# A change to a kernel

A Trainium2 kernel in Tile. Each change is traced through the code before it is run; then its result is given, and at the end why.

## The inputs

From the reference program:

~~~python
kernel_name = 'mk_conv_preact_d4_conv_nchw64_d0df46'
~~~

The reference program's inputs, by name, type and shape:

~~~text
x: float32 [4, 64, 256, 256]
L0_conv_w_in: float32 [384, 64]
L0_conv_w_dw: float32 [384, 1, 3, 3]
L0_conv_fft_filter: float32 [384, 1, 1, 8, 5]
L0_conv_w_out: float32 [64, 192]
L1_conv_kernel: float32 [64, 64, 3, 3]
L2_conv_core: float32 [64, 64, 1, 1]
L2_conv_periphery: float32 [8]
L2_conv_threshold: float32 [1]
L2_conv_scale: float32 [1]
L3_conv_weights1: float32 [64, 64, 16, 16, 2]
L3_conv_weights2: float32 [64, 64, 16, 16, 2]
~~~

## The kernel

This version passes the check below. Parts that the changes do not touch are left out, as marked.

~~~python
from contextlib import ExitStack
from itertools import count
import numpy as np
import concourse.bass as bass
import concourse.tile as tile
from concourse import mybir
from concourse._compat import with_exitstack
F32 = mybir.dt.float32
U32 = mybir.dt.uint32
AF = mybir.ActivationFunctionType
ALU = mybir.AluOpType
PSUM = bass.MemoryType.PSUM
DRAM = bass.MemoryType.DRAM
C = 64
HID = 192
PATCH = 8
# ... lines 17 to 19 left out
def _patch_kernel():
# ... lines 21 to 23 left out
    for kw in range(p // 2 + 1):
        edge = kw in (0, p // 2)
        for kh in range(p // 2 + 1 if edge else p):
# ... lines 27 to 31 left out
            rows.append(np.cos(ang).ravel())
            pick.append(sel.ravel())
            if not (edge and kh in (0, p // 2)):
                rows.append(np.sin(ang).ravel())
                pick.append(sel.ravel())
    fwd = np.array(rows)
    inv = np.linalg.inv(fwd)
    base = np.einsum("dr,r,rf->fdr", inv, fwd[:, 0], np.array(pick)).sum(-1).reshape(-1, p, p)
    i = np.arange(-p + 1, p + 2) % p
    return base[:, i[:, None], i[None, :]].reshape(base.shape[0], -1)
def _fno_dft(H, W):
    m = MODES
    kh = np.concatenate([np.arange(m), np.arange(-m, 0)])
# ... lines 45 to 49 left out
    ew = np.stack([np.concatenate([cw, -sw], 1), np.concatenate([sw, cw], 1)], 1)
# ... lines 51 to 54 left out
    iw = np.concatenate([ck * cw.T, -ck * sw.T], 0)
    return eh, ew, ei, np.concatenate([iw] * 4, 0)
def _constants(H, W):
# ... lines 58 to 63 left out
    half = np.arange(128) // C
    ones = half[:, None] == half[None, :]
    g32 = (np.arange(128) % 32) // (C // GROUPS)
    avg32 = (g32[:, None] == g32[None, :]) / np.sum(g32 == 0)
    chan = np.arange(128) % C
    sel32 = np.stack([np.arange(128)[:, None] + 32 * k == chan[None, :] for k in range(2)], 1)
    sel32[32:] = False
    out = {
        "c_ident": np.eye(128), "c_avg32": avg32, "c_sel32": sel32, "c_kext": _patch_kernel(), "c_avg": avg, "c_avgp": avgp, "c_avgx": avgx,
        "c_ones": ones, "c_eh": eh, "c_ew": ew, "c_ei": ei, "c_iw": iw,
    }
    return {k: np.ascontiguousarray(v, dtype=np.float32) for k, v in out.items()}
def _layouts(i):
    turn = np.arange(HID).reshape(-1, 2, 2).transpose(1, 0, 2).reshape(2, 3, 32)
# ... lines 78 to 84 stand in the diff
        "w_in": a["L0_conv_w_in"][by_block].T,
        "w_dw": a["L0_conv_w_dw"].reshape(2 * HID, 9)[order].reshape(3, 128, 9).transpose(1, 0, 2),
        "filt": a["L0_conv_fft_filter"].reshape(2 * HID, 40)[order].T,
        "w_out": a["L0_conv_w_out"].T[by_class],
        "k3": a["L1_conv_kernel"].transpose(1, 2, 3, 0),
        "core": a["L2_conv_core"].reshape(C, C).T,
        "peri": np.broadcast_to(a["L2_conv_periphery"], (128, 8)),
        "thr": np.broadcast_to(a["L2_conv_threshold"], (128, 1)),
        "scl": np.broadcast_to(a["L2_conv_scale"], (128, 1)),
        "wf": np.stack([a["L3_conv_weights1"], a["L3_conv_weights2"]])
# ... lines 95 to 98 left out
class _Net:
    def __init__(self, ctx, tc, a):
        self.tc, self.nc, self.a = tc, tc.nc, a
        self.B, _, self.H, self.W = a["x"].shape
        nc = self.nc
        cp = self.cp = ctx.enter_context(tc.tile_pool(name="const", bufs=1))
# ... lines 105 to 111 left out
        self.norms = []
# ... lines 113 to 124 left out
    def slot(self, k, name):
        return self.slots.tile([128, 11, self.W + 2], F32, tag=f"y{k}", name=name)
    def next_norms(self):
        for parts in list(self.norms):
            if next(parts, self) is self:
                self.norms.remove(parts)
    def stats_tile(self, name, n):
        return self.sp.tile([128, 72, 6], F32, tag="bst", name=name)[:, 0:n]
    def group_norm(self, *args):
        for _ in self.group_norm_parts(*args):
            pass
    def sums_parts(self, n, b, acc, c, size):
# ... lines 137 to 146 left out
        return self.group_norm_parts(n, b, aggregate)
    def group_norm_parts(self, n, b, bst, avg=None):
        same, moved = avg or (self.avg, self.avg)
        nc, sp = self.nc, self.sp
        mv = sp.tile([128, 2], F32, tag="mv", name=f"mv{n}_{b}")
        if callable(bst):
            bst(mv)
        else:
            nc.vector.bn_aggr(mv, bst.rearrange("p n s -> p (n s)"))
        yield
        ps = self.small(f"gn{n}_{b}")
        nc.tensor.matmul(ps[:, 0:1], same, mv[:, 0:1], start=True, stop=True)
        if moved is not same:
            nc.tensor.matmul(ps[:, 1:2], moved, mv[:, 0:1], start=True, stop=True)
        gm = sp.tile([128, 1], F32, tag="gm", name=f"gm{n}_{b}")
        nc.vector.tensor_copy(gm, ps[:, 0:1])
        d = sp.tile([128, 1], F32, tag="gd", name=f"gd{n}_{b}")
        nc.vector.tensor_sub(d, mv[:, 0:1], gm)
        q = sp.tile([128, 1], F32, tag="gq", name=f"gq{n}_{b}")
        nc.vector.scalar_tensor_tensor(q, d, d, mv[:, 1:2], ALU.mult, ALU.add)
        if moved is not same:
            nc.vector.tensor_copy(gm, ps[:, 1:2])
        yield
        ps2 = self.small(f"gv{n}_{b}")
        nc.tensor.matmul(ps2[:, 0:1], moved, q, start=True, stop=True)
        v = sp.tile([128, 1], F32, tag="gv", name=f"gvs{n}_{b}")
        nc.vector.tensor_scalar(v, ps2[:, 0:1], EPS, None, ALU.add)
        r, nb = self.r[n][:, b : b + 1], self.nb[n][:, b : b + 1]
        nc.gpsimd.tensor_tensor(r, v, self.mhalf, ALU.pow)
        nc.vector.scalar_tensor_tensor(nb, gm, -1.0, r, ALU.mult, ALU.mult)
    def group_norm32_parts(self, n, b, bst):
        nc, sp, avg, sel = self.nc, self.sp, self.avg32, self.sel32
        mv = sp.tile([128, 2, 2], F32, tag="mv2", name=f"mv{n}_{b}")
        for k in range(2):
            nc.vector.bn_aggr(mv[:, k, :], bst[:, k].rearrange("p n s -> p (n s)"))
# ... lines 182 to 205 left out
    def normalize(self, dst, src, n, b, p0=0, p1=128):
        self.nc.scalar.activation(
            dst, src, AF.Identity, bias=self.nb[n][p0:p1, b : b + 1], scale=self.r[n][p0:p1, b : b + 1]
        )
    def layer0(self, dst):
        with ExitStack() as ctx:
            self._layer0(ctx, dst)
    def _layer0(self, ctx, dst):
        tc, nc, a, B, H, W = self.tc, self.nc, self.a, self.B, self.H, self.W
        pool = lambda name, bufs, **k: ctx.enter_context(tc.tile_pool(name=name, bufs=bufs, **k))
        pp = pool("l0p", 1, space=PSUM)
        turn = count()
        def banks(name):
            return pp.tile([128, 2, 512], F32, tag=f"p{next(turn) % 4}", name=name)
        self.small = lambda name: banks(name)[:, 0, :]
        P = PATCH
        HW2 = W // 2
        NP = H // P
        HC = W // P // 2 + 1
        CW = 2 * HC
        NJ = H // 8
        Q = 32
        NC = 112
        PB = HID // 4
        NR = 11
        L = CW * NR
        NG = PB // 4
        halves = [slice(0, C), slice(C, 128)]
        quarters = [slice(k * Q, (k + 1) * Q) for k in range(4)]
        blocks = [(b, i0) for b in range(B) for i0 in range(-1, NP, NR)]
        NB, NI = len(blocks), len(blocks) // B
        cp = pool("l0c", 1)
        p_xn, p_x = pool("l0xn", NR + 1), pool("l0x", 4)
# ... lines 239 to 245 stand in the diff
            n = 4 * W // 512
            for i in range(n):
                nc.vector.bn_stats(bst[:, k * n + i, :], tf[:, i * 512 : (i + 1) * 512])
        new_bst0 = lambda b: self.sp.tile([128, NJ * 4 * W // 512, 6], F32, tag="bst0", name=f"bst0_{b}")
        ctx_a = ExitStack()
        p_a = ctx_a.enter_context(tc.tile_pool(name="l0a", bufs=1))
        p_s = ctx_a.enter_context(tc.tile_pool(name="l0as", bufs=7))
        filt, kext = self.load("filt", p_a), self.load("c_kext", p_a)
        wdw = self.load("w_dw", p_a)
        tab = p_a.tile([128, 6, 5, 225], F32, name="tab")
        kx = p_a.tile([128, 17, 17], F32, name="kx")
        def tables(t):
# ... lines 258 to 260 left out
            at = lambda y, x: kx[:, y : y + 15, x : x + 15]
            for y in range(3):
                w = lambda x: wdw[:, t, 3 * y + x : 3 * y + x + 1]
                o = lambda c: tab[:, y, c].rearrange("p (u v) -> p u v", v=15)
                nc.vector.tensor_scalar(o(0), at(y, 0), w(0), None, ALU.mult)
                nc.vector.tensor_scalar(o(1), at(y, 2), w(2), None, ALU.mult)
                nc.vector.scalar_tensor_tensor(o(2), at(y, 1), w(1), o(0), ALU.mult, ALU.add)
                nc.vector.scalar_tensor_tensor(o(3), at(y, 1), w(1), o(1), ALU.mult, ALU.add)
                nc.vector.scalar_tensor_tensor(o(4), at(y, 2), w(2), o(2), ALU.mult, ALU.add)
# ... lines 270 to 273 left out
        ROWS = {"own": {6: 3, 7: 0}, "next": {6: 2, 7: 4}}
        COLS = {"own": {6: 2, 7: 0}, "next": {6: 1, 7: 3}}
        def pieces():
# ... lines 277 to 279 left out
            for base, rk, ck in ((32, "own", "own"), (96, "own", "next"), (112, "next", "own"), (140, "next", "next")):
                for r in (6, 7):
                    for q in (6, 7):
                        out.append(((ROWS[rk][r], COLS[ck][q]), r, q, 1, 1, base + 2 * (r - 6) + q - 6, 1))
                if rk == "own":
                    for q in (6, 7):
                        out.append(((5, COLS[ck][q]), 0, q, 6, 1, base + 4 + q - 6, 2))
                if ck == "own":
                    for r in (6, 7):
                        out.append(((ROWS[rk][r], 4), r, 0, 1, 6, base + 16 + 6 * (r - 6), 1))
            out.append(full(5, 2, 4, 32 + 28))
            return out
        def weights(t, copies):
            for hh in range(2):
                T = p_a.tile([128, 4, 8, NC + Q], F32, tag=f"T{hh}", name=f"T_{t}_{hh}")
                nc.gpsimd.memset(T[:, :, :, 116:128], 0.0)
                for k, ((yr, xc), r, q, rn, qn, col, step) in enumerate(pieces()):
                    tb = tab[:, yr, xc]
                    dims = [(-15, 4), (-1, 8)] + ([(15, rn)] if rn > 1 else []) + ([(1, qn)] if qn > 1 else [])
                    s = bass.AP(
                        tensor=tb.tensor, offset=tb.offset + (r + 7 - 4 * hh) * 15 + q + 7, ap=[tb.ap[0]] + dims
                    )
                    n = rn * qn
                    d = T[:, :, :, col : col + (n - 1) * step + 1 : step]
                    if n == 1:
                        d = d.rearrange("p a b c -> p a (b c)")
                    copies[k % len(copies)](d, s)
                for h in range(2):
# ... lines 308 to 317 stand in the diff
        wo6 = cp.tile([128, C], F32, name="wo6")
        rows_of = lambda p: [
            (blocks[p][0], blocks[p][1] + t) for t in range(NR + 1) if 0 <= blocks[p][1] + t < NP
        ]
        def load_x(row, p_x=p_x):
            b, i = row
            x0[row] = p_x.tile([128, P, HW2], F32, tag="x", name=f"x0_{b}_{i}")
            for s in range(2):
                nc.sync.dma_start(x0[row][halves[s]], a["x"][b, :, P * i : P * i + P, s * HW2 : (s + 1) * HW2])
        def normalize_x(row):
            b, i = row
            xn = xns[row] = p_xn.tile([128, HW2 // P, P, P], F32, tag="xn", name=f"xn_{b}_{i}")
            self.normalize(
                xn.rearrange("p m r w -> p r m w"), x0.pop(row).rearrange("p r (m w) -> p r m w", w=P), 0, b
            )
        E1, O1, O2, E2 = 0, HC, 1, HC
        def expand(p, kb, t):
            b, i0 = blocks[p]
            ps = [banks(f"psu_{p}_{kb}_{t}_{s}") for s in range(2)]
            xn = xns[b, i0 + t]
            lo, hi = halves
            pairs = t % 2 == 0
            for k in range(2):
                for m in range(4):
                    n, at = 2 * (4 * k + m), slice(2 * PB * m, 2 * PB * (m + 1))
                    for s in range(2):
                        if pairs:
                            nc.tensor.matmul(
                                ps[s][:, k, at], xn[halves[s], n : n + 2].rearrange("p n r w -> p (n r w)"),
                                win[halves[s], kb, 0 : 2 * PB], start=True, stop=True,
                            )
                            continue
                        for odd in range(2):
                            nc.tensor.matmul(
                                ps[s][halves[1 - odd], k, at], xn[halves[s], n + odd].rearrange("p r w -> p (r w)"),
                                win[halves[s], kb, PB * (1 - odd) : PB * (3 - odd)], start=True, stop=True,
                            )
            at = lambda h, o: u[h, :, t * CW + o : t * CW + o + 8].rearrange("p c (s m) -> p c s m", s=2)
            for s, copy in enumerate((nc.scalar.copy, nc.vector.tensor_copy)):
                v = ps[s][:, :, 0 : 8 * PB].rearrange("p s (m c) -> p c s m", m=4)
                if pairs:
                    for h, o, k, c in ((lo, O1, lo, 0), (hi, O2, lo, PB), (lo, E1 + 1, hi, 0), (hi, E2 + 1, hi, PB)):
                        copy(at(h, 8 * s + o), v[k, c : c + PB])
                    continue
                copy(at(slice(0, 128), 8 * s + 1), v[:, 0:PB])
                copy(at(hi, 8 * s + E2 + 1), v[lo, PB:])
                copy(at(lo, 8 * s + O1), v[hi, PB:])
        def load_w(j):
# ... lines 366 to 374 stand in the diff
            v = u[halves[h], c]
            o, step = (((E1, O1 - E1), (O1, E1 + 1 - O1)), ((E2, O2 - E2), (O2, E2 + 1 - O2)))[h][right]
            return bass.AP(
                tensor=v.tensor, offset=v.offset + down * CW + o, ap=[v.ap[0], [CW, NR], [step, 2], [1, HC]]
            )
        def convolve(p, kb, g):
            ps = [banks(f"pc_{p}_{kb}_{g}_{k}") for k in range(2)]
            G = NG * kb + g
            w = wl[p * (HID // 8) + G // 2]
            out = lambda lo, m, k, h: ps[k][lo : lo + m, h, 0:L].rearrange("p (i x j) -> p i x j", i=NR, x=2)
            for k in range(2):
# ... lines 386 to 392 stand in the diff
                for k in range(2):
                    for c in range(2):
# ... lines 395 to 401 stand in the diff
            h = p_h.tile([128, 2, L], F32, tag="h", name=f"h_{p}_{kb}_{g}")
            for k in range(2):
                nc.scalar.activation(h[:, k], ps[k][:, 0, 0:L], AF.Gelu)
                nc.vector.tensor_mul(h[:, k], h[:, k], ps[k][:, 1, 0:L])
# ... lines 406 to 504 stand in the diff
                nc.sync.dma_start(t[halves[s]], src_t[b, :, j, s])
        def next_stats(b, j):
            if b not in bst0s:
                bst0s[b] = new_bst0(b)
            input_stats(st.pop((b, j)), j, bst0s[b])
            if j == NJ - 1:
                self.norms.append(self.group_norm_parts(0, b, bst0s.pop(b)))
        ordered = tc.manual_schedule(
            engines={
                mybir.EngineType.PE, mybir.EngineType.DVE, mybir.EngineType.Activation, mybir.EngineType.SP
            }
        )
        with ordered:
# ... lines 518 to 520 left out
            parts = {}
            def first_stats(k):
                if k >= NJ:
                    return
                t = parts[k] = p_s.tile([128, 4, W], F32, tag="x", name=f"st_{k}")
                nc.sync.dma_start(t.rearrange("p r w -> p (r w)"), flat[:, 4 * W * k : 4 * W * (k + 1)])
            for s in range(2):
                nc.sync.dma_start(win[halves[s]], a["w_in"].rearrange("c (k n) -> c k n", k=4))
                nc.sync.dma_start(wo6[halves[s]], a["w_out"][128:HID])
            nc.sync.dma_start(wo1, a["w_out"][0:128])
# ... lines 531 to 533 left out
            for k in range(NJ):
# ... lines 535 to 537 left out
                input_stats(parts.pop(k), k, bst0)
                first_stats(k + 7)
            rows = rows_of(0)
            for row in rows[:7]:
                load_x(row, p_s)
            for row in rows[7:11]:
                load_x(row)
            for j in range(3):
                load_w(j)
            self.group_norm(0, 0, bst0, avgs)
            for k, row in enumerate(rows):
# ... lines 549 to 555 stand in the diff
            sources = [[p_1, p_6, p_r]]
            rows_u = u[:, :, 0 : (NR + 1) * CW].rearrange("p c (t w) -> p c t w", w=CW)
            lo, hi = halves
            nc.gpsimd.memset(rows_u[lo, :, :, E1], 0.0)
            nc.gpsimd.memset(rows_u[lo, :, :, O1 + HC - 1], 0.0)
            nc.gpsimd.memset(rows_u[hi, :, :, 0], 0.0)
# ... lines 562 to 584 stand in the diff
                b, i0 = blocks[p]
                rows = rows_of(p)
                after = rows_of(p + 1) if p + 1 < NB else []
                fresh = [row for row in after if row not in xns]
                for t in (0, NR):
                    if not 0 <= i0 + t < NP:
                        nc.gpsimd.memset(rows_u[:, :, t], 0.0)
                nk = [] if b + 1 >= B else list(range(p % NI * NJ // NI, (p % NI + 1) * NJ // NI))
                loaded = []
                for kb in range(4):
# ... lines 595 to 600 stand in the diff
                            load_w(p * (HID // 8) + G // 2 + 3)
                        convolve(p, kb, g)
                        if g < NG - 1:
# ... lines 604 to 609 stand in the diff
                                    for k in loaded[: 1 if nk else 2]:
                                        next_stats(b + 1, loaded.pop(0))
                                if nk:
                                    k = nk.pop(0)
                                    load_stats(b + 1, k)
                                    loaded.append(k)
                            if kb == 2 and g == NG - 1:
                                for row in fresh[:4]:
                                    load_x(row)
                        elif 0 <= g - 1 < len(fresh):
# ... lines 620 to 623 left out
                for row in rows:
                    if row not in after:
                        xns.pop(row)
    def layer1(self, src, dst):
        with ExitStack() as ctx:
            self._layer1(ctx, src, dst)
    def _layer1(self, ctx, src, dst):
        tc, nc, a, B, H, W = self.tc, self.nc, self.a, self.B, self.H, self.W
# ... lines 632 to 635 left out
        turn = count()
        def pair(name):
            return pp.tile([128, 2, 512], F32, tag=f"p{next(turn) % 4}", name=name)
# ... lines 639 to 641 left out
        halves = [slice(0, C), slice(C, 128)]
        xns = [self.slot(2, f"xn1_{k}")[:, 0:10] for k in range(2)]
# ... lines 644 to 646 left out
        NI = len(its)
        xt, ts, ms, sums, outs, acc, folded = ({} for _ in range(7))
        def load(n):
            if n >= NI:
                return
            b, r0 = its[n]
            x = xt[n] = self.slot(n % 2, f"x1_{n}")[:, 0:10, 0:W]
            for s in range(2):
                top = r0 + 8 * s - 1
                i0, i1 = max(0, -top), min(10, H - top)
                nc.sync.dma_start(x[halves[s], i0:i1], src[b][:, top + i0 : top + i1, :])
# ... lines 658 to 660 left out
        for s in range(2):
            nc.sync.dma_start(wk[halves[s]], a["k3"])
        gs = [wk[:, 0]] + [cp.tile([128, 3, C], F32, name=f"wg{k}") for k in range(2)] + [wk[:, 2]]
        side = cp.tile([128, 3, C], F32, name="wside")
        nc.vector.tensor_add(side, wk[:, 0], wk[:, 2])
        for g, op in ((gs[1], nc.vector.tensor_add), (gs[2], nc.vector.tensor_sub)):
            op(g, side, wk[:, 1])
            nc.vector.tensor_scalar(g, g, 0.5, None, ALU.mult)
        half = cp.tile([128, C], F32, name="half")
        for s in range(2):
            nc.vector.tensor_scalar(half[halves[s]], self.ident[halves[s], halves[s]], 0.5, None, ALU.mult)
        junk = cp.tile([128, 2, 4, W], F32, name="junk")
        def fold(b):
# ... lines 674 to 678 left out
            nc.vector.scalar_tensor_tensor(w[:, 0], half, t[:, 0:1], gs[1][:, 1], ALU.mult, ALU.add)
            nc.vector.tensor_scalar(w[:, 1], half, t[:, 0:1], None, ALU.mult)
            nc.vector.tensor_sub(w[:, 1], gs[2][:, 1], w[:, 1])
            folded[b] = t[:, 1:2], w
        def normalize(n):
            if n >= NI:
                return
            b, r0 = its[n]
            x, xn = xt.pop(n), xns[n % 2]
            i0, i1 = 0, 10
            if r0 == 0:
                i0 = 1
# ... lines 691 to 697 left out
            self.normalize(xn[:, i0:i1, 1:W1], x[:, i0:i1], 1, b)
        def transform(n, *which):
            if n >= NI:
# ... lines 701 to 713 left out
        def product(n, i):
            m = ms[n, i] = pair(f"m{i}_{n}")
            w = [gs[i][:, dx] for dx in range(3)]
            if i in (1, 2):
                w[1] = folded[its[n][0]][1][:, i - 1]
            for dx in range(3):
                for s in range(2):
                    for j in range(2):
                        nc.tensor.matmul(
                            rows2(m)[halves[j], s], w[dx][halves[s]],
                            ts[n][halves[s], i, 2 * j : 2 * j + 2, dx : dx + W],
                            start=(dx == 0), stop=(dx == 2),
                        )
        def fetch(n):
            t = sums[n, 1] = p_s.tile([128, 2, 512], F32, tag="s1", name=f"s1_{n}")
            nc.scalar.activation(t, ms.pop((n, 1)), AF.Identity, bias=folded[its[n][0]][0])
        def middle(n):
            m1, m2 = sums.pop((n, 1)), ms.pop((n, 2))
# ... lines 732 to 734 left out
        def result(n, i):
# ... lines 736 to 738 left out
            nc.vector.tensor_add(
                outs[n][:, :, r : r + 3 : 2], rows2(ms.pop((n, i))), rows2(sums.pop((n, i)))
            )
        def finish(n):
# ... lines 743 to 745 left out
            o = outs.pop(n)
# ... lines 747 to 754 left out
            v = dst[b][:, r0 : r0 + 16, :].rearrange("c (s j r) w -> j c s r w", s=2, j=2)
            for j in range(2):
                nc.gpsimd.dma_start(v[j], o[halves[j]])
            if r0 + 16 == H:
                self.norms.append(self.sums_parts(2, b, acc.pop(b), acc.pop(("c", b)), H * W // 2))
# ... lines 760 to 763 left out
        ):
# ... lines 765 to 767 left out
            for n in range(NI):
# ... lines 769 to 782 left out
                ts.pop(n)
            finish(NI - 1)
    def layer2(self, src, dst):
        with ExitStack() as ctx:
            self._layer2(ctx, src, dst)
    def _layer2(self, ctx, src, dst):
        tc, nc, a, B, H, W = self.tc, self.nc, self.a, self.B, self.H, self.W
        pool = lambda name, bufs, **k: ctx.enter_context(tc.tile_pool(name=name, bufs=bufs, **k))
        cp, p_q = pool("l2c", 1), pool("l2q", 5)
        p_z, p_m, p_s, p_r = pool("l2z", 1), pool("l2m", 2), pool("l2s", 4), pool("l2r", 3)
        p_d, pp = pool("l2d", 1), pool("l2p", 1, space=PSUM)
        turn = count()
        def pair(name):
            return pp.tile([128, 2, 512], F32, tag=f"p{next(turn) % 4}", name=name)
        self.small = lambda name: pair(name)[:, 0, :]
        rows2 = lambda t: t.rearrange("p z (r w) -> p z r w", r=2)
        Q = 32
        W1 = W + 1
        halves = [slice(0, C), slice(C, 128)]
        quarters = [slice(k * Q, (k + 1) * Q) for k in range(4)]
        z = p_z.tile([128, 2, 10, W + 2], F32, name="z")
        its = [(b, r0) for b in range(B) for r0 in range(0, H, 32)]
        NI = len(its)
        xt, xn, rt, q, masks, sels, po, bst = ({} for _ in range(8))
        def load(n, g, s, ins=None):
            if n >= NI:
                return
            b, r0 = its[n]
            if s == 0:
                xt[n, g] = self.slot(((2 * n + g) % 3) % 2, f"x2_{n}_{g}")[:, 0:10, 0:W]
            top = r0 + 16 * g + 8 * s - 1
            i0, i1 = max(0, -top), min(10, H - top)
            d = nc.sync.dma_start(xt[n, g][halves[s], i0:i1], src[b][:, top + i0 : top + i1, :])
# ... lines 816 to 820 left out
        xns = [self.slot(k, f"xn2_{i}")[:, 0:10] for i, k in enumerate((2, 2, 1))]
        for t in xns + [z[:, 0], z[:, 1]]:
            nc.gpsimd.memset(t[:, :, 0 : W + 2 : W1], 0.0)
        ones = cp.tile([128, Q], F32, name="ones")
# ... lines 825 to 829 left out
        for s in range(2):
            nc.sync.dma_start(wc[halves[s]], a["core"])
        eye = cp.tile([128, Q], F32, name="eye2")
        nc.vector.tensor_copy(eye, self.ident[:, 0:Q])
        for k in range(1, 4):
            nc.vector.tensor_add(eye, eye, self.ident[:, k * Q : (k + 1) * Q])
        wp = cp.tile([128, 8, Q], F32, name="wp")
# ... lines 837 to 844 left out
        def load_r(n, h, g, ins=None):
            if n >= NI:
                return
            if g == 0:
                rt[n, h] = p_r.tile([128, 2, 2, 2 * W], F32, tag="r", name=f"r2_{n}_{h}")
            for j in range(4):
                d = nc.sync.dma_start(rt[n, h][quarters[j], g], outer(src, n, h, j)[:, g])
                if ins:
                    self.after(d, ins)
        def normalize(n, g):
            if n >= NI:
                return
            b, r0 = its[n]
            x = xt.pop((n, g))
            t = xn[n, g] = xns[(2 * n + g) % 3]
            i0, i1 = 0, 10
            if r0 == 0 and g == 0:
                i0 = 1
# ... lines 863 to 868 left out
            self.normalize(t[:, i0:i1, 1:W1], x[:, i0:i1], 2, b)
        def differ(n, g, k):
            if n >= NI:
                return
            t = xn[n, g]
            rows, cols, p0, p1 = (
# ... lines 875 to 881 left out
            nc.vector.tensor_sub(d, p0, p1)
            nc.scalar.activation(d, d, AF.Square)
        parts = ((0, 0, 1), (0, 0, 0), (1, 1, 0), (1, 0, 0), (2, 1, 1), (2, 0, 0), (3, 1, 0), (3, 0, 1))
        def divergence(n, g, loads={}):
            if n >= NI:
                return
            ps = rows2(pair(f"div_{n}_{g}"))
            for m, (k, r, o) in enumerate(parts):
                for h in range(2):
                    for j in range(4):
                        ins = nc.tensor.matmul(
                            ps[quarters[j], h], ones[halves[h]],
                            q[n, g, k][halves[h], r + 2 * j : r + 2 * j + 2, o : o + W],
                            start=(m == 0), stop=(m == 7), tile_position=(h * C, j * Q),
                        )
                for f, args in loads.get(m, ()):
                    f(*args, ins)
            for k in range(4):
                del q[n, g, k]
            po["d", n, g] = ps
        def compare(n, g, *steps):
            if n >= NI:
                return
            if "d" in steps:
                d = q["d", n, g] = p_d.tile([128, 2, 2 * W], F32, tag="d", name=f"d_{n}_{g}")
                nc.scalar.activation(rows2(d), po.pop(("d", n, g)), AF.Identity, bias=nthr)
            if "m" in steps:
                d = q.pop(("d", n, g))
                m = masks[n, g] = p_m.tile([128, 2, 2 * W], F32, tag=f"m{g}", name=f"m_{n}_{g}")
                nc.vector.tensor_scalar(m, d, scl, 0.0, ALU.mult, ALU.is_gt)
        def convolve(n):
            if n >= NI:
                return
            for k in range(5):
                ps = rows2(pair(f"psz_{n}_{k}"))
                for h in range(2):
                    for g in range(2):
                        nc.tensor.matmul(
                            ps[halves[g], h], wc[halves[h]], xn[n, g][halves[h], 2 * k : 2 * k + 2, 1:W1],
                            start=True, stop=True, tile_position=(h * C, g * C),
                        )
                nc.scalar.copy(z[:, :, 2 * k : 2 * k + 2, 1:W1], ps)
        def tap(ps, w, n, h, dy, dx, **flags):
            for g in range(2):
                for k in range(2):
                    i = 2 * g + k
                    for j in range(4):
                        ins = nc.tensor.matmul(
                            rows2(ps[g])[quarters[j], k], w[quarters[i]],
                            z[quarters[i], h, 2 * j + dy : 2 * j + dy + 2, dx : dx + W],
                            tile_position=(i * Q, j * Q), **flags,
# ... lines 933 to 940 left out
        def periphery(n, h, loads={}):
            ps = po["o", n, h] = [pair(f"one_{n}_{h}_{g}") for g in range(2)]
            for k, (dy, dx) in enumerate(taps):
                ins = tap(ps, wp[:, k], n, h, dy, dx, start=(k == 0), stop=(k == 7))
                for f, args in loads.get(k, ()):
                    f(*args, ins)
        def select(n, h):
            ps = po.pop(("o", n, h))
# ... lines 949 to 951 left out
        def add_residual(n, h):
            for g in range(2):
                r = rt[n, h][:, g]
                nc.vector.tensor_add(r, r, sels.pop((n, h, g)))
            for j in range(4):
                for g in range(2):
                    nc.gpsimd.dma_start(outer(dst, n, h, j)[:, g], rt[n, h][quarters[j], g])
        def statistics(n, h, *gs):
            b, r0 = its[n]
            if b not in bst:
                bst[b] = self.stats_tile(f"bst3_{b}", H // 4).rearrange("p (k n) s -> p k n s", k=2)
            r = rt[n, h]
            for g in gs:
                for k in range(2):
                    nc.vector.bn_stats(bst[b][:, k, r0 // 8 + 2 * g + h, :], r[:, g, k])
            if r0 + 32 == H and h == 1 and 1 in gs:
                self.norms.append(self.group_norm32_parts(3, b, bst.pop(b)))
# ... lines 969 to 972 left out
        ):
# ... lines 974 to 983 left out
            for g in range(2):
                load_r(0, 0, g)
                normalize(1, g)
            for n in range(NI):
# ... lines 988 to 999 left out
                periphery(n, 1, {0: [(load_r, (n, 1, 0))], 3: [(load_r, (n, 1, 1))]})
# ... lines 1001 to 1008 left out
                divergence(n + 1, 1, {1: [(load_r, (n + 1, 0, 0))], 5: [(load_r, (n + 1, 0, 1))]})
# ... lines 1010 to 1016 left out
                for h in range(2):
                    rt.pop((n, h))
                for g in range(2):
                    masks.pop((n, g), None)
                    xn.pop((n, g), None)
    def layer3(self, src, dst):
        with ExitStack() as ctx:
            self._layer3(ctx, src, dst)
    def _layer3(self, ctx, src, dst):
        tc, nc, a, B, H, W = self.tc, self.nc, self.a, self.B, self.H, self.W
        pool = lambda c, name, bufs, **k: c.enter_context(tc.tile_pool(name=name, bufs=bufs, **k))
        M = MODES
        NH, NW = H // 128, W // 128
        CC, NK = 4, 2
        NX, NY = 8, 5
        turn = count()
        def load(b, c0, name, x=None):
            if x is None:
                k = next(turn) % NX
                if k < 6:
                    x = self.slot(k % 3, name).rearrange("p r w -> p (r w)")[:, 0 : CC * NH * W]
# ... lines 1038 to 1040 left out
            nc.sync.dma_start(
                x.rearrange("p c n w -> p c (n w)"),
                src[b][c0 : c0 + CC].rearrange("c (p n) w -> p c (n w)", n=NH),
# ... lines 1044 to 1046 left out
        parts = [(B - 1, c0) for c0 in range(C - NX * CC, C, CC)]
        parts += [(b, c0) for b in (B - 1, *range(B - 1)) for c0 in range(0, C, CC) if (b, c0) not in parts]
        again, bigs = {}, []
        def load_again(i, pool=None):
            k, (b, c0) = (i - NX) % (NX + NY), parts[i]
            name, x = f"x4_{b}_{c0}", None
# ... lines 1053 to 1056 left out
            elif k < NY:
                x = pool.tile([128, CC, NH, W], F32, tag="x", name=name)
            again[i] = load(b, c0, name, x)
        first = {c0: load(0, c0, f"x3_0_{c0}") for c0 in range(0, NX * CC, CC)}
# ... lines 1061 to 1067 left out
        halves = [slice(0, C), slice(C, 128)]
        with ExitStack() as c2:
            p_w = pool(c2, "l3w", 2)
# ... lines 1071 to 1073 left out
            wts, xs = {}, {}
            self.small = lambda name: ps_m.tile([128, 512], F32, tag="m", name=name)
            def load_w(k0):
                wt = wts[k0] = p_w.tile([128, 2, NK, M * C], F32, tag="w", name=f"wt_{k0}")
                nc.sync.dma_start(wt, a["wf"][:, :, k0 : k0 + NK])
            NG = C // CC
            ahs, ms, xws = {}, {}, {}
            ah_of = lambda b, n: ahs[b][n].rearrange("p (s g k r) c -> p g r k s c", s=2, g=4, k=4)
            def along_h(b, c0):
                x = first.pop(c0, None) if b == 0 else None
                x = xs[b, c0] = x or load(b, c0, f"x3_{b}_{c0}")
                ps = ps_a.tile([128, 2, W], F32, tag="a", name=f"psa_{b}_{c0}")
                for n in range(NH):
                    for j in range(2):
                        nc.tensor.matmul(
                            ps[halves[j]], eh[:, n, :], x[:, 2 * j : 2 * j + 2, n, :],
# ... lines 1090 to 1109 left out
            def along_w(b):
                psx = ps_x.tile([128, 4, 128], F32, tag="x", name=f"psx_{b}")
                for n in range(NW):
                    for ri in range(2):
                        for g in range(4):
                            nc.tensor.matmul(
# ... lines 1116 to 1118 left out
                                tile_position=(0, 32 * g),
# ... lines 1120 to 1143 left out
            groups = [(b, c0) for b in range(B) for c0 in range(0, C, CC)]
# ... lines 1145 to 1163 left out
            for k0 in range(0, M, NK):
                if k0 + NK < M and k0 > 0:
                    load_w(k0 + NK)
                wt = wts[k0]
# ... lines 1168 to 1180 left out
        with ExitStack() as c2:
# ... lines 1182 to 1196 left out
            for i, (b, c0) in enumerate(parts):
# ... lines 1198 to 1206 left out
                for o0 in range(c0, c0 + CC, 4):
# ... lines 1208 to 1215 left out
                    for o in range(4):
                        q = slice(32 * o, 32 * o + 32)
                        psy = ps_y.tile([128, NH, W], F32, tag="y", name=f"psy3_{b}_{o0}_{o}")
                        for n in range(NH):
                            nc.tensor.matmul(
                                psy[:, n, :], z[q, n], iw[q, :], start=True, stop=True,
                                tile_position=(32 * o, 0),
# ... lines 1223 to 1236 left out
    net.slots = ctx.enter_context(tc.tile_pool(name="slot", bufs=2))
# ... lines 1238 to 1240 left out
def kernel(**inputs):
    import concourse.bacc as bacc
    from concourse.bass_utils import run_bass_kernel_spmd
    B, _, H, W = inputs["x"].shape
# ... lines 1245 to 1255 left out
~~~

## The check

Each version is built for the chip and then run in the instruction-level simulator with its race detector on. The run must end, and the outputs must be finite and agree with the reference within bounds. A version can fail by a data race, a semaphore race, a deadlock, NaN or inf, wrong values, a read of memory that it has not written, or a refusal by the build. The simulator fills memory that was never written with NaN and refuses most reads of bytes that still belong to an earlier tile. Tile gives a tile its slot at its first write; tiles of one tag take their slots in the order in which the code first writes them, while other ready work may be reordered; a deadlock over slots is found when the kernel is built.

## Change 1, to the kernel above

~~~diff
--- before.py
+++ after.py
@@ -78,7 +78,7 @@
     order = np.stack([turn, HID + turn]).transpose(2, 0, 1, 3).ravel()
     n = HID // 4
     by_block = np.concatenate([np.r_[k : k + n, HID + k : HID + k + n, k : k + n] for k in range(0, HID, n)])
-    by_class = np.concatenate([turn[:, 0:2].ravel(), turn[:, 2].ravel()])
+    by_class = np.concatenate([turn[0, 2], turn[1].ravel(), turn[0, 0:2].ravel()])
     a = {k: np.asarray(v) for k, v in i.items()}
     out = {
         "x": a["x"],
@@ -239,7 +239,7 @@
         p_w, p_h = pool("l0w", 4), pool("l0h", 4)
         dr = ctx.enter_context(tc.tile_pool(name="l0d", bufs=1, space=DRAM))
         p_g = ctx.enter_context(tc.tile_pool(name="l0g", bufs=2, space=DRAM))
-        wts = [dr.tile([2, 64, 2, Q, NC], F32, name=f"wt{t}") for t in range(HID // C)]
+        wts = [dr.tile([2, 64, Q, 2, NC], F32, name=f"wt{t}") for t in range(HID // C)]
         src_t = a["x"].rearrange("b c (j s r) w -> b c j s r w", r=4, s=2)
         def input_stats(t, k, bst):
             tf = t.rearrange("p r w -> p (r w)")
@@ -308,10 +308,11 @@
                     for k, cols in ((0, [(0, 0, C), (C, 96, NC - C)]), (1, [(0, Q, NC)])):
                         for n0, c0, n in cols:
                             nc.gpsimd.dma_start(
-                                wts[t][h, 32 * hh : 32 * hh + 32, k, :, n0 : n0 + n].rearrange("i c n -> c i n"),
+                                wts[t][h, 32 * hh : 32 * hh + 32, :, k, n0 : n0 + n].rearrange("i c n -> c i n"),
                                 T[quarters[2 * h + k], :, :, c0 : c0 + n].rearrange("p a b n -> p (a b) n"),
                             )
         xns, x0, wl, st, gs, bst0s, bst1, loads, rts = ({} for _ in range(9))
+        tasks = []
         xr = lambda v: v.rearrange("c (i r) w -> r c i w", r=P)
         win = cp.tile([128, 4, 3 * PB], F32, name="win")
         wo1 = cp.tile([128, C], F32, name="wo1")
@@ -366,9 +367,9 @@
             p, k = divmod(j, HID // 8)
             if p >= NB:
                 return
-            w = wl[j] = p_w.tile([128, 2, 4, NC], F32, tag="w", name=f"w_{j}")
+            w = wl[j] = p_w.tile([128, 4, 2, NC], F32, tag="w", name=f"w_{j}")
             nc.sync.dma_start(
-                w, wts[k // 8][:, :, :, 4 * (k % 8) : 4 * (k % 8) + 4].rearrange("h i k c n -> (h i) k c n")
+                w, wts[k // 8][:, :, 4 * (k % 8) : 4 * (k % 8) + 4].rearrange("h i c k n -> (h i) c k n")
             )
         UNITS = ((64, 16, 0, 1), (80, 28, 1, 0), (108, 4, 1, 1))
         def cells(h, c, down, right):
@@ -386,7 +387,7 @@
                 for c in range(2):
                     for h in range(2):
                         nc.tensor.matmul(
-                            out(C * c, C, k, h), w[halves[h], k, 2 * (G % 2) + c, 0:C], cells(h, 4 * g + 2 * k + c, 0, 0),
+                            out(C * c, C, k, h), w[halves[h], 2 * (G % 2) + c, k, 0:C], cells(h, 4 * g + 2 * k + c, 0, 0),
                             start=True, stop=False, tile_position=(h * C, c * C), skip_group_check=True,
                         )
             for n, (c0, m, down, right) in enumerate(UNITS):
@@ -395,7 +396,7 @@
                         q = C * c + Q * (1 - k)
                         for h in range(2):
                             nc.tensor.matmul(
-                                out(q, m, k, h), w[halves[h], k, 2 * (G % 2) + c, c0 : c0 + m],
+                                out(q, m, k, h), w[halves[h], 2 * (G % 2) + c, k, c0 : c0 + m],
                                 cells(h, 4 * g + 2 * k + c, down, right),
                                 start=False, stop=(n == 2), tile_position=(h * C, q), skip_group_check=True,
                             )
@@ -406,99 +407,102 @@
             if p not in gs:
                 gs[p] = p_g.tile([2, HID // 2, 2 * Q, L], F32, tag="g", name=f"g_{p}")
             nc.gpsimd.dma_start(gs[p][:, 2 * G : 2 * G + 2].rearrange("k c p l -> (c p) k l"), h)
-        def planes(r):
+        def plane(k, r, q):
             if r < 5:
-                return [(0, 6 * r, 0, 6), (1, 4 + 2 * r, 6, 2)]
-            if r == 5:
-                return [(0, 30, 0, 2), (1, 28, 2, 4), (1, 14, 6, 2)]
-            return [(1, 16 + 6 * (r - 6), 0, 6), (1, 2 * (r - 6), 6, 2)]
+                x, at = (0, 6 * r + q) if q < 6 else (1, 4 + 2 * r + q - 6)
+            elif r == 5:
+                x, at = (0, 30 + q) if q < 2 else (1, 28 + q - 2) if q < 6 else (1, 14 + q - 6)
+            else:
+                x, at = (1, 16 + 6 * (r - 6) + q) if q < 6 else (1, 2 * (r - 6) + q - 6)
+            return (x ^ k) * Q + at
         def rows_in(p, r):
             b, i0 = blocks[p]
             lo, hi = (max(0, -i0), NR) if r < P - 1 else (0, min(NR, NP - 1 - i0))
-            return lo, hi, i0 + lo + (r == P - 1), (r + 1) % P
-        def load_g(p, r, half):
-            pools, queues = sources[p == NB - 1], (nc.sync, (nc.sync, nc.scalar)[p == NB - 1])
-            g1 = pools[0].tile([128, 4, L], F32, tag="g1", name=f"g1_{p}_{r}_{half}")
-            g6 = pools[1].tile([128, 2, L], F32, tag="g6", name=f"g6_{p}_{r}_{half}")
-            loads[p, r, half] = g1, g6
-            q0 = 4 * half
-            for x, p0, q, n in planes(r):
-                part = lambda lo, m: (max(q, lo), min(q + n, lo + m))
-                for k in range(2):
-                    at = (x ^ k) * Q + p0 - q
-                    lo, hi = part(q0, 4)
-                    if lo < hi:
-                        queues[k].dma_start(g1[halves[k], lo - q0 : hi - q0], gs[p][k, 0:C, at + lo : at + hi])
-                    for s in range(2):
-                        lo, hi = part(q0 + 2 * s, 2)
-                        if lo < hi:
-                            queues[k].dma_start(
-                                g6[quarters[2 * s + k], lo - q0 - 2 * s : hi - q0 - 2 * s],
-                                gs[p][k, C : HID // 2, at + lo : at + hi],
-                            )
-        def load_r(p, r):
-            lo, hi, j0, rr = rows_in(p, r)
-            rt = rts[p, r] = sources[p == NB - 1][2].tile([128, NR, HW2], F32, tag="r", name=f"r_{p}_{r}")[:, 0 : hi - lo]
+            return lo, hi, i0 + (r == P - 1), (r + 1) % P
+        def load_g(p, n):
+            if not (0 <= p < NB and n < 16):
+                return
+            rr, q0 = (2 * (n // 4), 2 * (n // 4) + 1), 2 * (n % 4)
+            last = p == NB - 1
+            pools, queues = sources[last], (nc.sync, (nc.sync, nc.scalar)[last])
+            g1 = pools[0].tile([128, 2, 2 * L], F32, tag="g1", name=f"g1_{p}_{n}")
+            g6 = pools[1].tile([128, 2, L], F32, tag="g6", name=f"g6_{p}_{n}")
+            loads[p, n] = g1, g6
+            parts = [(g1[Q:128], 1, slice(0, HID // 2), q0, 2), (g1[0:Q], 0, slice(C, HID // 2), q0, 2)]
+            parts += [(g6[halves[q]], 0, slice(0, C), q0 + q, 1) for q in range(2)]
+            for at, (dst_, k, pairs, q, m) in enumerate(parts):
+                first, second = (plane(k, r, q) for r in rr)
+                v = gs[p][k, pairs, first]
+                ap = lambda ap: bass.AP(tensor=v.tensor, offset=v.offset, ap=[v.ap[0], *ap])
+                if second > first:
+                    queues[at % 2].dma_start(dst_, ap([[(second - first) * L, 2], [1, m * L]]))
+                    continue
+                for x, at_ in enumerate((first, second)):
+                    v = gs[p][k, pairs, at_]
+                    queues[at % 2].dma_start(dst_[:, x], ap([[1, m * L]]))
+        def load_r(p, n):
+            if not (0 <= p < NB and n < P // 2):
+                return
+            rt = rts[p, n] = sources[p == NB - 1][2].tile([128, NR, W], F32, tag="r", name=f"r_{p}_{n}")
             for s in range(2):
-                nc.sync.dma_start(
-                    rt[halves[s]], xr(a["x"][blocks[p][0]])[rr][:, j0 : j0 + hi - lo, s * HW2 : (s + 1) * HW2]
-                )
-        def load_half(p, r, half):
-            if 0 <= p < NB and r < P:
-                if half == 0:
-                    load_r(p, r)
-                load_g(p, r, half)
-        def project(p, r, half):
+                lo, hi, j0, rr = rows_in(p, 2 * n + s)
+                nc.sync.dma_start(rt[halves[s], lo:hi], xr(a["x"][blocks[p][0]])[rr][:, j0 + lo : j0 + hi])
+        def split(lo, hi):
+            out = [(k, min(2, hi - k)) for k in range(lo, hi, 2)]
+            if len(out) < (NR + 1) // 2:
+                out[-1:] = [(hi - 2, 1), (hi - 1, 1)]
+            return out
+        def project(p, n):
             b, i0 = blocks[p]
-            lo, hi, j0, rr = rows_in(p, r)
-            m = hi - lo
-            po, rt = banks(f"po_{p}_{r}_{half}"), rts[p, r]
-            n = m * 16
-            def moving(g, bank, s, x):
-                at = lambda q: (O1 + 8 * s, E1 + 1 + 8 * s)[x] if q < 7 else (E1 + 8 * s, O1 + 8 * s)[x]
-                o, d = at(2 * bank), at(2 * bank + 1) - at(2 * bank)
-                return bass.AP(
-                    tensor=g.tensor, offset=g.offset + lo * CW + o, ap=[g.ap[0], [L + d, 2], [CW, m], [1, 8]]
-                )
-            out = lambda bank, s, x: po[halves[s], bank, 0 : 2 * n].rearrange(
-                "p (q i j x) -> p x q i j", q=2, i=m, x=2
-            )[:, x]
-            g1, g6 = loads.pop((p, r, half))
-            for k in range(2):
-                for x in range(2):
-                    for s in range(2):
-                        nc.tensor.matmul(
-                            out(k, s, x), wo1, moving(g1[:, 2 * k], 2 * half + k, s, x),
-                            start=(x == 0), stop=False, skip_group_check=True,
-                        )
-            for x in range(2):
-                for k in range(2):
-                    for s in range(2):
-                        nc.tensor.matmul(
-                            out(k, s, x), wo6[halves[k]],
-                            moving(g6[halves[k], 0], 2 * half + k, s, x),
-                            start=False, stop=True, tile_position=(k * C, s * C), skip_group_check=True,
-                        )
-            rv = rt.rearrange("p i (j w) -> p w (i j)", w=P)
-            pv = po[:, 0:2, 0 : 2 * n].rearrange("p b (k n) -> p b k n", k=2)
-            if half == 0:
-                v = rv[:, 1:5].rearrange("p (b k) n -> p b k n", k=2)
-                nc.vector.tensor_add(v, v, pv)
-                return
-            v = rv[:, 5:7]
-            nc.vector.tensor_add(v, v, pv[:, 0])
-            v = bass.AP(tensor=rv.tensor, offset=rv.offset + 7, ap=[rv.ap[0], [-7, 2], rv.ap[2]])
-            nc.vector.tensor_add(v, v, pv[:, 1])
+            k, q0 = n // 4, 2 * (n % 4)
+            po, rt = banks(f"po_{p}_{n}"), rts[p, k]
+            g1, g6 = loads.pop((p, n))
+            for q in range(2):
+                for s in range(2):
+                    nc.tensor.matmul(
+                        po[halves[s], q, 0:L], wo1, g1[:, s, q * L : (q + 1) * L],
+                        start=True, stop=False, skip_group_check=True,
+                    )
+            for q in range(2):
+                for s in range(2):
+                    nc.tensor.matmul(
+                        po[halves[s], q, 0:L], wo6[halves[q]], g6[halves[q], s],
+                        start=False, stop=True, tile_position=(q * C, s * C), skip_group_check=True,
+                    )
+            sides = [(halves[s], *rows_in(p, 2 * k + s)) for s in range(2)]
+            if sides[0][1:3] == sides[1][1:3]:
+                groups = [(slice(0, 128), *sides[0][1:3])]
+            else:
+                groups = [side[:3] for side in sides]
+            for q in range(2):
+                even, odd = (O1, E1 + 1) if q0 + q < 7 else (E1, O1)
+                for h, lo, hi in groups:
+                    v, m = po[h, q], hi - lo
+                    v = bass.AP(
+                        tensor=v.tensor, offset=v.offset + lo * CW + even,
+                        ap=[v.ap[0], [CW, m], [odd - even, 2], [1, W // P // 2]],
+                    )
+                    o = rt[h, lo:hi].rearrange("p i (j x w) -> p w i x j", x=2, w=P)[:, (q0 + q + 1) % P]
+                    nc.vector.tensor_add(o, o, v)
+            if n % 4 < 3:
+                return
+            for side in sides:
+                h, lo, hi, j0, rr = side
+                nc.gpsimd.dma_start(xr(dst[b])[rr][:, j0 + lo : j0 + hi], rt[h, lo:hi])
             if b not in bst1:
                 bst1[b] = (self.stats_tile(f"bst1_{b}", 72), count())
             bst, slot = bst1[b]
-            for k in range(0, m, 4):
-                v = rt[:, k : min(k + 4, m)].rearrange("p i w -> p (i w)")
-                nc.vector.bn_stats(bst[:, next(slot), :], v)
-            if p % NI == NI - 1 and r == P - 1:
-                self.norms.append(self.group_norm_parts(1, b, bst))
-            for s in range(2):
-                nc.gpsimd.dma_start(xr(dst[b])[rr][:, j0 : j0 + m, s * HW2 : (s + 1) * HW2], rt[halves[s]])
+            def stats(at, chunks):
+                for h, (i, m) in chunks:
+                    nc.vector.bn_stats(bst[h, at, :], rt[h, i : i + m].rearrange("p i w -> p (i w)"))
+            chunks = zip(*([(h, c) for c in split(lo, hi)] for h, lo, hi in groups))
+            tasks.extend((stats, next(slot), c) for c in chunks)
+            if p % NI == NI - 1 and n == 15:
+                tasks.append((lambda *x: self.norms.append(self.group_norm_parts(1, b, bst)), 0, 0))
+        def task(n=1):
+            for _ in range(min(n, len(tasks))):
+                f, *args = tasks.pop(0)
+                f(*args)
         def load_stats(b, j):
             t = st[b, j] = p_x.tile([128, 4, W], F32, tag="x", name=f"st{b}_{j}")
             for s in range(2):
@@ -549,7 +553,7 @@
                 normalize_x(row)
             ctx_a.close()
             p_1, p_6 = (pool(n, 2, side="right") for n in ("l0g1", "l0g6"))
-            p_r = pool("l0r", 2, side="right")
+            p_r = pool("l0r", 1, side="right")
             ctx_u = ExitStack()
             u = ctx_u.enter_context(tc.tile_pool(name="l0u", bufs=1))
             u = u.tile([128, PB, (NR + 1) * CW + 2], F32, name="u")
@@ -562,23 +566,28 @@
             nc.gpsimd.memset(rows_u[hi, :, :, E2], 0.0)
             nc.gpsimd.memset(u[:, :, (NR + 1) * CW :], 0.0)
             for p in range(NB + 1):
-                units = iter([(r, half) for r in range(P) for half in range(2)] if p > 0 else [])
-                ahead = 1
+                units = iter(range(16) if p > 0 else [])
+                ahead = 2
                 if p == NB:
                     ctx_u.close()
-                    sources.append([pool("l0g1e", 6), pool("l0g6e", 6), pool("l0re", 3)])
-                    ahead = 3
-                for r in range(ahead):
-                    for half in range(2):
-                        load_half(p - 1, r, half)
+                    sources.append([pool("l0g1e", 6), pool("l0g6e", 6), pool("l0re", 2)])
+                    ahead = 6
+                    for n in range(2):
+                        load_r(p - 1, n)
+                for n in range(ahead):
+                    load_g(p - 1, n)
                 def unit():
-                    at = next(units, None)
-                    if at:
-                        project(p - 1, *at)
-                        load_half(p - 1, at[0] + ahead, at[1])
+                    n = next(units, None)
+                    if n is not None:
+                        project(p - 1, n)
+                        load_g(p - 1, n + ahead)
                 if p == NB:
-                    for k in range(2 * P):
+                    for n in range(16):
                         unit()
+                        if n % 4 == 1 and n > 4:
+                            load_r(p - 1, n // 4 + 1)
+                        task(4)
+                    task(len(tasks))
                     while self.norms:
                         self.next_norms()
                     break
@@ -595,6 +604,8 @@
                     for t in range(NR + 1):
                         if 0 <= i0 + t < NP:
                             expand(p, kb, t)
+                        if t == 8:
+                            load_r(p - 1, kb)
                     for g in range(NG):
                         G = NG * kb + g
                         if g % 2 == 0:
@@ -604,6 +615,8 @@
                             self.next_norms()
                         if g in (1, 4, 7, 10):
                             unit()
+                        else:
+                            task()
                         if kb < 3:
                             if g % 3 == 0:
                                 if len(loaded) == 2 or not nk:
~~~

### Trace

**Step 1. The hunks, in order.**
- `by_class`: a new row order for `w_out`, so new contents of `wo1` and `wo6`.
- `wts`, the weight store, `load_w` and `convolve`: the axes k and c change places in DRAM and in `w`.
- `tasks = []`: a list of deferred calls.
- `planes` becomes `plane(k, r, q)`. `rows_in` returns j0 without lo.
- `load_g(p, n)`: `g1` is [128,2,2L], `g6` is [128,2,L]; hand-built DRAM patterns.
- `load_r(p, n)`: `rt` is [128,NR,W], with row phase 2n+s on half s.
- `project(p, n)`: new matmuls and adds; statistics are put into `tasks`.
- Pool `l0r` goes from 2 bufs to 1, `l0re` from 3 to 2.
- The main loop: `ahead` 2 or 6, `load_r(p - 1, kb)` at `t == 8`, `task()` where no unit runs.

**Step 2. The numbers.** `rows2` splits 512 columns into two rows of W, so W = 256. With H = 256, as the 72 statistics slots suggest, NP = 32, HC = 17, CW = 34, L = 374, NG = 12 and NI = 3 (i0 = -1, 10, 21).

**Step 3. Do weights and data still agree on channels?** `turn[k]` at flat index 2G+c is channel 4G+2k+c, which is what `gs[p][k, 2G+c]` holds. New `wo1` rows 0–31 are `turn[0, 2]`, and `g1[0:Q]` reads k=0, pairs 64–95. Rows 32–127 are `turn[1]`, and `g1[Q:128]` reads k=1, pairs 0–95. `wo6` is `turn[0, 0:2]`, and `g6[halves[q]]` reads k=0, pairs 0–63. They agree.

**Step 4. Planes and DRAM patterns.** For r=5, old `(1, 28, 2, 4)` gives 28+q-2, and `plane` gives the same; r=0 and r=7 match too. For q0 = 0, 2, 4, 6 the planes of q0 and q0+1 are adjacent in every branch, so one run of 2L is right. For rr=(4,5), q0=2, k=1: first = 58, second = 28, so the negative step goes to the two-DMA branch. There `v` is rebound before the lambda reads it. Shapes match: [96,2,2L] and [64,2,L].

**Step 5. The swapped weight axes.** The store writes `[t][h, i, :, k, n]`, `load_w` takes `h i c k n`, and both matmuls index `[halves[h], 2*(G%2)+c, k, …]`. All four changed together.

**Step 6. Projection arithmetic.** Each `po[halves[s], q, 0:L]` gets a `wo1` matmul with start and a `wo6` matmul with stop; 374 columns fit a bank. The add reads E1+1 and O1 for q<7, else E1 and O1, over 16 columns, as the old `moving` did with 8s. The target column is (q0+q+1)%8, so q=7 goes to column 0. `lo*CW` in the PSUM read pairs with `rt[h, lo:hi]`. This holds.

**Step 7. Statistics slots.** `split(0,11)` gives 6 chunks. `split(1,11)` gives 5 and becomes 6; `split(0,10)` likewise. So every row pair makes 6 statistics tasks, and 6·4·3 = 72 slots fill the tile. Each half sees 32 rows per phase, so equal averaging holds.

**Step 8. When is `rt` free for the next row pair, with `l0r` at one buffer?** Take p = 1 (NB is at least 3), projecting block 0.
- kb=0: `load_r(0, 0)` at t=8. Units n = 0, 1, 2, 3 run at g = 1, 4, 7, 10.
- At g=10, n=3 does not return early; it stores `rt` and extends `tasks` with 6 `stats` calls, each a `bn_stats` reading this `rt`.
- g=11 runs `task()` once, since the branch is `if g in (1, 4, 7, 10): unit() else: task()`. Five readers of `rt[0,0]` are still unwritten.
- kb=1: the `expand` loop reaches t=8 and calls `load_r(p - 1, kb)`. No `task()` is in that loop. This asks for a second tile of tag "r" while the only slot belongs to `rt[0,0]`.
- g=0 runs the second task. g=1 runs `unit()`, n=4, whose `nc.vector.tensor_add(o, o, v)` reads and writes `rt[0,1]`. The remaining four tasks come at g = 2, 3, 5 and 6.

**Step 9. Can anything break that order?** The slot is released only after all readers of `rt[0,0]`, including the four `bn_stats` at g = 2, 3, 5, 6. Those are VectorE instructions, as is the add at g=1, and `manual_schedule` names `EngineType.DVE`, so VectorE keeps code order inside `with ordered`. The Trainium skill's PSUM page describes the VectorE queue as strict FIFO, so nothing in the engine lifts the later statistics over a waiting add. The add needs the SP load of `rt[0,1]`; that load needs the slot; the slot needs statistics behind the add. The cycle is closed.

There is a second cycle. SP is ordered too, so `load_w(24p+6kb+3)` at g=0 stands behind the blocked `load_r`. `convolve` at g=6 needs that weight, and its VectorE multiply precedes the last task at g=6. Moving the add alone would not clear it.

**Step 10. The tail, p == NB.** `l0re` has two buffers. After unit 3, `task(4)` runs four tasks, after unit 4 the last two, and `load_r(p-1, 2)` follows unit 5. Row pair 0 is free by then; 9→3 behaves alike, and 13→4 is cut off by the guard. This path is sound, in contrast to the main loop.

**Step 11. `g1` and `g6` slots.** Two buffers, ahead 2: `load_g(n+2)` follows `project(n)` in the code, so the release lies behind it. With 6 bufs and ahead 6 it is the same. `gs` is read out within iteration p, by 4·4 = 16 units. No cycle here.

**Step 12. Weighing.** Indices, channel orders and PSUM use hold where traced. SBUF totals cannot be formed from the printed lines, though `l0r` keeps its bytes (2·5632 = 11264). The one fault is the single `l0r` slot whose last readers are deferred past the next tile's load and first use. It is met on every schedule that respects the named engine order, at p=1, kb=1, and should surface as a slot deadlock when the kernel is built. What could overturn this is only a looser meaning of `manual_schedule` that lets VectorE reorder.

Verdict before the run: it deadlocks (chance of passing: 7 in 100).

### Result

The version deadlocked.

~~~text
DeadlockException: Deadlock detected!
Tile r_0_1_5539 (needed by I-5540, InstDMACopy from kernel.py::449) is waiting for a slot of tag 'r' of pool 'l0r' (bufs=1); all of that tag's slots are held by r_0_0_4559.
Tile pc_1_1_3_1_5797 (needed by I-5802, InstMatmult from kernel.py::389) is waiting for a slot of tag 'p1' of pool 'l0p' (bufs=1); all of that tag's slots are held by po_0_4_5736.
If the tiles on a line above must be live at the same time, raise bufs= for their tag or give some of them another tag.
  line 1265, in kernel: with tile.TileContext(nc) as tc:
~~~

## Trying a fix

Step 8 found it and step 9 closed the cycle: `r_0_1` waits for `r_0_0`, `l0r`'s sole slot, while `pc_1_1_3_1` waits behind `po_0_4`, read by unit 4's blocked add. Pending `tasks` must precede `load_r`; draining there needs no second buffer.

~~~diff
--- before.py
+++ after.py
@@ -606,4 +606,5 @@
                             expand(p, kb, t)
                         if t == 8:
+                            task(len(tasks))
                             load_r(p - 1, kb)
                     for g in range(NG):
~~~

All six statistics of a row pair now stand in VectorE order before the next `load_r`, so the slot depends only on earlier adds, those statistics and the output DMA. The drain also covers the pair carried from one block to the next. No bytes or PSUM banks are added, and the 72 statistics slots stay. The remaining risks are a value or race fault that the build deadlock hid, and the left-out `next_norms` condition; both weigh less than the closed cycle. Chance of passing: 86 in 100.

The patched version passed the check.

The pass confirms that draining the pending reads at t=8 cures the fault under the check; the patched version was not run on a chip. "Pending `tasks` must precede `load_r`" is too strong: standing before the add of unit 4 would also do. The `next_norms` condition, which the forecast calls left out, is printed: `if g < NG - 1:`. Given up is part of the deferral: five statistics tasks now stand together between `expand` calls.

## Why change 1 failed

Within `with ordered`, VectorE keeps code order, so a tile's write may not wait on readers that stand behind that write's own users. The order comes from the engine list, the release from Tile's slot rule. Before the change, `bn_stats` stood inside `project`, ahead of the next row's adds, and tag "r" had two buffers.

On a chip. The build stops while the instructions are being ordered, so no program exists and nothing reaches a chip.

The trace in hindsight. Steps 8 and 9 decided it, and both hold: one slot, five readers left at the load, four behind the add. The deadlock settles the doubt in step 12: VectorE did not lift the later statistics over the add.

Step 2's H = 256 is inferred from the 72 slots. The second cycle of step 9, `load_w` behind the blocked `load_r`, is not named by the message; its arithmetic holds, and the patched version does not have it, because `load_r` no longer waits on later tasks. The stopped build left steps 3 to 7 on values unsettled; the patched version keeps those lines and passed the simulator.

To carry over. When a change cuts a tag's buffers or defers reads of its tiles, find the tile that takes over each slot, and check that no read of the old tile stands, in engine order, behind an instruction that waits, directly or through another queue, for the new tile's load.
